# A change to a kernel

A Trainium2 kernel in raw Bass. Each change is traced through the code before it is run; then its result is given, and at the end why.

## The inputs

The reference program's inputs, by name, type and shape:

~~~text
x: float32 [64, 64, 128]
ctx_1024: float32 [64, 64, 128]
g_xattn: float32 [1]
g_ffn: float32 [1]
L0_xattn_ln1_g: float32 [128]
L0_xattn_ln1_b: float32 [128]
L0_xattn_ln2_g: float32 [128]
L0_xattn_ln2_b: float32 [128]
L0_xattn_Wq: float32 [128, 128]
L0_xattn_Wk: float32 [128, 128]
L0_xattn_Wv: float32 [128, 128]
L0_xattn_Wfc: float32 [128, 128]
L0_ffn_Wg: float32 [128, 8]
L0_ffn_Ws1: float32 [128, 256]
L0_ffn_Ws3: float32 [128, 256]
L0_ffn_Ws2: float32 [256, 128]
L0_ffn_We1: float32 [8, 128, 256]
L0_ffn_We3: float32 [8, 128, 256]
L0_ffn_We2: float32 [8, 256, 128]
~~~

## The kernel

This version passes the check below. Parts that the changes do not touch are left out, as marked.

~~~python
from contextlib import ExitStack
import concourse.bass as bass
from concourse import mybir
ALU = mybir.AluOpType
ACT = mybir.ActivationFunctionType
AX_X = mybir.AxisListType.X
F32 = mybir.dt.float32
F32R = mybir.dt.float32r
I32 = mybir.dt.int32
P = 128
EPS = 1e-5
def gated_attention_and_experts(nc, x, ctx_in, g_xattn, g_ffn, ln1_g, ln1_b, ln2_g, ln2_b,
                                wq, wk, wv, wfc, wg, ws1, ws3, ws2, we1, we3, we2, out, w_dram):
    B, L, D = x.shape
    E, _, F = we1.shape
    HEADS = 16
    HD = D // HEADS
    SCALE = float(HD) ** -0.5
    NT = B * L // P
    HG = HEADS // 4
    CG = HG * HD
    NE = E + 1
    FH = F // P
    CH = 4
    NC = NT // CH
    CT = CH * P
    UP = 2 * F
    EW = UP + FH * D
    WALL = NE * EW
    WSL = 2 * P
    SPLITS = WALL // WSL
    WS_FROM = NT - 1 - SPLITS
    T = B * L
    ROWS = CT
    SLOTS = (2 * T + E * (ROWS - 1)) // ROWS
    JMAX = T // ROWS
    DYN = SLOTS - E
    XROWS = (E - 1) * T + (DYN + 1) * ROWS
    XW = D + 2
    NOWHERE = 1000.0
    ZROWS = 8
    YROWS = 2 * T + SLOTS * ROWS
    XALL = -(-XROWS // (P * ZROWS)) * P * ZROWS
    WBUF = 3
    RING = 6
    XBUF = 4
    SHARED = NC
    BEFORE = 6
    LB = 4
    MVS = 4 * LB
    UNITS = SHARED + SLOTS
    GROUPS = [(0, 8), (8, 16), (16, 24), (24, 28), (28, 32)]
    NG = len(GROUPS)
    QW = 4 * HD
    QT = D // QW
    NHP = HEADS // 2
# ... lines 57 to 60 left out
    xs = nc.dram_tensor("expert_rows", (XALL, XW), F32).ap()
    ys = nc.dram_tensor("token_sums", (YROWS, D), F32).ap()
    with ExitStack() as stack:
        def sb(name, shape, dt=F32):
            return stack.enter_context(nc.sbuf_tensor(name, shape, dt))
        def sem(name):
            return stack.enter_context(nc.semaphore(name))
# ... lines 68 to 117 left out
        GT = max(z - a for a, z in GROUPS)
# ... lines 119 to 157 left out
        def by_tile(v):
            return v.rearrange("p (t e) -> p t e", e=E)
        ps = stack.enter_context(nc.psum_tensor("ps", [P, 8, 512], F32))
        p_in = ps[:, 0, 0:2 * D].rearrange("p (a d) -> p a d", a=2)
# ... lines 162 to 206 left out
        exp_done = sem("exp_done")
        prob_turned = sem("prob_turned")
        probT_done = sem("probT_done")
        o_ready = sem("o_ready")
        inv_done = sem("inv_done")
        attn_ready = sem("attn_ready")
        sums_ready = sem("sums_ready")
        fc_ready = sem("fc_ready")
        x2_ready = sem("x2_ready")
        stats2_done = sem("stats2_done")
        aggr2_done = sem("aggr2_done")
        xT_f32_ready = sem("xT_f32_ready")
        xn2_ready = sem("xn2_ready")
        xn2_turned = sem("xn2_turned")
        xT_lo_ready = sem("xT_lo_ready")
        w_hi_ready = sem("w_hi_ready")
        w_split = sem("w_split")
        logits_ready = sem("logits_ready")
        gate_exp = sem("gate_exp")
        route = sem("route")
        g_ready = sem("g_ready")
        u_ready = sem("u_ready")
        h_done = sem("h_done")
        h_hi_done = sem("h_hi_done")
        y_ready = sem("y_ready")
        silu_done = sem("silu_done")
        zeros_set = sem("zeros_set")
        rows_zero = sem("rows_zero")
        tables_ready = sem("tables_ready")
        table_step = sem("table_step")
        counted = sem("counted")
        ranked = sem("ranked")
        pos_ready = sem("pos_ready")
        totals_ready = sem("totals_ready")
        slots_ready = sem("slots_ready")
        scattered = sem("scattered")
        wbuf_in = [sem(f"wbuf{i}_in") for i in range(WBUF)]
        xrows_in = [sem(f"xrows{i}_in") for i in range(XBUF)]
        rows_turned = sem("rows_turned")
        rows_hi = sem("rows_hi")
        rows_lo = sem("rows_lo")
        low_done = sem("low_done")
        yT_ready = sem("yT_ready")
        y_turned = sem("y_turned")
        y_taken = sem("y_taken")
        ys_stored = [sem(f"ys{i}_stored") for i in range(2)]
        second_found = sem("second_found")
        scaled = sem("scaled")
        shares_ready = sem("shares_ready")
        got = [sem(f"got{c}") for c in range(NC)]
        first_added = sem("first_added")
        result_ready = sem("result_ready")
        block = stack.enter_context(nc.Block())
        FIRST, LAST = -3, NT + 5
        def attention_steps(step, first, unit):
            for t in range(FIRST, LAST + 1):
                step(t, t % 2)
                if t == NT:
                    first()
                if NT < t < LAST:
                    unit(t - NT - 1)
        EARLY = LAST - NT - 1
        def expert_units(unit):
            for n in range(EARLY, UNITS):
                unit(n)
        def within(i):
            return not isinstance(i, int) or 0 <= i < NT
        def reused(i, n=2):
            return not isinstance(i, int) or i >= n
        def up_bank(f, which):
            return 2 * (1 - f) + which
        def slot_of(n):
            return n - BEFORE if BEFORE <= n < BEFORE + SLOTS else None
        def chunk_of(n):
            return n if n < BEFORE else n - SLOTS
        def w_of(n, low):
            s = slot_of(n)
            if s is not None and s >= E:
                return (wbuf_lo if low else wbuf_hi)[:, (s - E) % WBUF, :]
            e = E if s is None else s
            return (w_lo if low else w_hi)[:, e * EW:(e + 1) * EW]
        def w_up(n, low, which, f):
            at = which * F + f * P
            return w_of(n, low)[:, at:at + P]
        def w_down(n, low, f):
            at = UP + f * D
            return w_of(n, low)[:, at:at + D]
        def x_chunk(n):
            return chunk_of(n) if slot_of(n) is None else slot_of(n) % 2
        def xT_tile(t, i):
            flat = t[:, :, :].rearrange("p c t -> p (c t)")
            return flat[:, i * P:(i + 1) * P] if isinstance(i, int) else flat[:, bass.ts(i, P)]
        def splits(t):
            return not isinstance(t, int) or WS_FROM <= t < WS_FROM + SPLITS
        def w_slice(t):
            t = t - WS_FROM
            return slice(t * WSL, (t + 1) * WSL) if isinstance(t, int) else bass.ts(t, WSL)
        GATE_STEP = [14, 22, 30, 34, None]
        COUNT_STEP = [16, 24, 32, 36, None]
        RANK_STEP = [17, 25, 33, 37, None]
        TAIL_UNIT = 4
        TURN_FROM = 1
        def turned_in(n):
            if n == BEFORE - 1:
                return [BEFORE, BEFORE + 1]
            return [n + 2] if n >= BEFORE and slot_of(n + 2) is not None else []
        def scatter_tiles(t):
            if 18 <= t < NT:
                return range(t - 18, t - 17)
            return {NT: [14], NT + 1: [15], NT + 2: [16, 17], NT + 3: [18, 19], NT + 4: [20, 21],
                    NT + 5: [22, 23]}.get(t, [])
        def x2_bank(t):
            return p_x2 if t <= NT else p_x2_turn if t == NT + 1 else p_x2_late
        IN_FROM = [0, 4, 8, 20]
        def stats_tiles(t):
            if t < 2:
                return {-2: [4, 5], -1: [6, 7], 0: [8, 9], 1: [10, 11]}.get(t, [])
            return [t + 10] if t + 10 < NT else []
        @block.sync
        def _(sp):
            for k, (i0, i1) in enumerate(zip(IN_FROM, IN_FROM[1:] + [NT])):
                sp.dma_start(c_sb[:, i0:i1, 0:D], ct[:, i0:i1, :]).then_inc(c_in[k], 16)
                sp.dma_start(x_sb[:, i0:i1, :], xt[:, i0:i1, :]).then_inc(x_in[k], 16)
                if k == 0:
                    sp.wait_ge(small_in, 16 * 7)
                    sp.wait_ge(w_in, 64)
            blocks = xs.rearrange("(n p r) d -> n p (r d)", p=P, r=ZROWS)
            def load_slice(j):
                if j >= RING:
                    sp.wait_ge(w_split, j - RING + 1)
                e, part = divmod(j, 3)
                if part < 2:
                    src = ((we1, we3)[part][e] if e < E else (ws1, ws3)[part])
                    to = w_raw[:, j % RING, :]
                else:
                    src = (we2[e] if e < E else ws2).rearrange("(h f) d -> f h d", f=P)
                    to = w_raw[:, j % RING, :].rearrange("p (h d) -> p h d", h=FH)
                sp.dma_start(to, src).then_inc(w_slice_in[j % RING], 16)
            def clear_rows(n):
                sp.dma_start(blocks[n], zeros[:, :]).then_inc(rows_zero, 16)
            for j in range(SPLITS):
                load_slice(j)
                if j == RING - 1:
                    sp.wait_ge(zeros_set, 2)
                if j >= RING:
                    for n in range(4 * (j - RING), 4 * (j - RING) + 4):
                        if n < XALL // (P * ZROWS):
                            clear_rows(n)
            def load_rows(s):
                at = s * T if s < E else sp.value_load(slot_row[0:1, s - E:s - E + 1], min_val=0, max_val=XROWS - ROWS)
                if s >= XBUF:
                    sp.wait_ge(rows_lo, s - XBUF + 1)
                rows = xs[at:at + ROWS, :] if s < E else xs[bass.ds(at, ROWS), :]
                sp.dma_start(xrows[:, s % XBUF, :, :].rearrange("p k d -> p (k d)"),
                             rows.rearrange("(p r) d -> p (r d)", p=P)).then_inc(xrows_in[s % XBUF], 16)
            def load_weights(s):
                b = (s - E) % WBUF
                e = sp.value_load(slot_w[0:1, s - E:s - E + 1], min_val=0, max_val=(E - 1) * EW)
                if s - E >= WBUF:
                    sp.wait_ge(y_ready, BEFORE + s - WBUF + 1)
                for to, of in ((wbuf_hi, w_hi), (wbuf_lo, w_lo)):
                    sp.dma_start(to[:, b, :].bitcast(F32), of[:, bass.ds(e, EW)].bitcast(F32)).then_inc(wbuf_in[b], 16)
            sp.wait_ge(w_split, SPLITS)
            sp.wait_ge(slots_ready, 1)
            for s in range(E, E + WBUF):
# ... lines 372 to 380 left out
            for m in range(2):
                sp.wait_ge(ys_stored[m], 64 * ((SLOTS + 1 - m) // 2))
            sp.wait_ge(y_ready, UNITS)
            for c in range(NC):
                for k, to in enumerate((got1, got2)):
# ... lines 386 to 394 left out
        def _(pool):
# ... lines 396 to 416 left out
            def tables():
# ... lines 418 to 422 left out
                pool.wait_ge(table_step, 1)
                pool.tensor_scalar(c_sb[:, :, D], c_sb[:, :, D], 1.0 / T, None, ALU.mult)
                pool.iota(nowhere[:, :, :], [[ROWS, SLOTS], [1, CH]], base=2 * T, channel_multiplier=CH,
                          allow_small_or_imprecise_dtypes=True)
# ... lines 427 to 444 left out
            def scatter(i):
                pool.wait_ge(pos_ready, 1 + [i < z for _, z in GROUPS].index(True))
                if i == 0:
                    pool.wait_ge(rows_zero, 16 * (XALL // (P * ZROWS)))
                for k in range(2):
                    pool.indirect_dma_start(out=xs, out_offset=bass.IndirectOffsetOnAxis(pos[:, k, i:i + 1], 0),
                                            in_=c_sb[:, i, :], in_offset=None).then_inc(scattered, 16)
            def scale_first(k, part):
                o = slice(k * LB % MVS, k * LB % MVS + LB)
                one = scale_in[:, o, 1]
                at = k * SC + 1
                if part == 0:
                    pool.wait_ge(aggr_done, (k + 1) * LB)
                    if k > 0:
                        pool.wait_ge(scale_ready, k)
                    pool.tensor_tensor(var_eps[:, :, :], mv[:, o, :, 1], eps[:, :, :], ALU.add).then_inc(scale_step, 1)
                    pool.wait_ge(scale_step, at + 1)
                    pool.tensor_tensor(one, var_eps[:, :, 1], minus_half[:, :, 1], ALU.pow).then_inc(scale_step, 1)
                if part == 1:
                    pool.wait_ge(scale_step, at + 2)
                    pool.tensor_tensor(var_x[:, :], mv[:, o, 1, 1], one, ALU.mult).then_inc(scale_step, 1)
                    pool.wait_ge(scale_step, at + 3)
                    pool.tensor_tensor(var_x[:, :], var_x[:, :], one, ALU.mult).then_inc(scale_step, 1)
                    pool.wait_ge(scale_step, at + 4)
                    pool.tensor_tensor(var_x[:, :], var_x[:, :], eps[:, :, 0], ALU.add).then_inc(scale_step, 1)
                if part == 2:
                    pool.wait_ge(scale_step, at + 5)
                    pool.tensor_tensor(rstd_b[:, :], var_x[:, :], minus_half[:, :, 0], ALU.pow).then_inc(scale_step, 1)
                    pool.wait_ge(scale_step, at + 6)
                    pool.tensor_tensor(one, rstd_b[:, :], one, ALU.mult).then_inc(scale_step, 1)
                if part == 3:
                    pool.wait_ge(scale_step, at + 7)
                    pool.tensor_tensor(scale_in[:, o, 0], var_eps[:, :, 0], minus_half[:, :, 0],
                                       ALU.pow).then_inc(scale_ready, 1)
            SC = 7
            def step(t, b):
                m = 1 - b
                i = t + 1
                if within(i):
                    pool.wait_ge(k_out, i + 1)
                    if reused(i):
                        pool.wait_ge(s_ready, i - 1)
                    shape = [P, 2, HG, L]
                    pool.tensor_tensor(k_mask[:, m, :, :, :],
                                       k_st[:, m, :, :].unsqueeze(2).broadcast_to(shape),
                                       head_mask[:, :].unsqueeze(1).unsqueeze(3).broadcast_to(shape),
                                       ALU.mult).then_inc(k_masked, 1)
                i = t - 4
                if within(i):
                    pool.wait_ge(var2_done, i + 1)
                    pool.tensor_tensor(rstd2[:, b:b + 1], var2_eps[:, b:b + 1], minus_half[:, 0, 0:1],
                                       ALU.pow).then_inc(scale2_ready, 1)
                i = t - 5
                if within(i):
                    pool.wait_ge(xT_f32_ready, i + 1)
                    pool.tensor_tensor(xT_tile(xT_lo, i), xT_f32[:, m, :], xT_tile(xT_hi, i).bitcast(F32),
                                       ALU.subtract).then_inc(xT_lo_ready, 1)
                if splits(t):
                    pool.wait_ge(w_hi_ready, t - WS_FROM + 1)
                    s = w_slice(t)
                    pool.tensor_tensor(w_lo[:, s], w_raw[:, (t - WS_FROM) % RING, :], w_hi[:, s].bitcast(F32),
                                       ALU.subtract).then_inc(w_split, 1)
                if t == 0:
                    for part in range(4):
                        scale_first(1, part)
                if t >= 2 and (t + 6) // LB < NT // LB:
                    scale_first((t + 6) // LB, (t + 6) % LB)
                if t == 0:
                    tables()
                for i in scatter_tiles(t):
                    scatter(i)
            def scatter_sums(n):
                s = slot_of(n)
                pool.wait_ge(y_taken, n + 1)
                for k in range(CH):
                    pool.indirect_dma_start(out=ys, out_offset=bass.IndirectOffsetOnAxis(y_at[:, s, k:k + 1], 0),
                                            in_=yrows[:, s % 2, k * D:(k + 1) * D], in_offset=None).then_inc(
                                                ys_stored[s % 2], 16)
            def unit(n):
                if n == TAIL_UNIT:
                    for i in range(24, 28):
                        scatter(i)
                if n == TAIL_UNIT + 1:
                    for i in range(28, 32):
                        scatter(i)
                if n >= TURN_FROM and slot_of(n - 1) is not None:
                    scatter_sums(n - 1)
            for part in range(4):
                scale_first(0, part)
            attention_steps(step, lambda: None, unit)
            expert_units(unit)
        @block.scalar
        def _(act):
            for t, src in ((wq_sb, wq), (wk_sb, wk), (wv_sb, wv), (wfc_sb, wfc)):
                act.dma_start(t[:, :], src).then_inc(w_in, 16)
            for k, src in enumerate((ln1_g, ln1_b, ln2_g, ln2_b)):
                act.dma_start(ln_sb[:, k:k + 1], src.rearrange("(d a) -> d a", a=1)).then_inc(small_in, 16)
            for k, src in enumerate((g_xattn, g_ffn)):
                act.dma_start(gate_raw[:, k:k + 1], src.partition_broadcast(P)).then_inc(small_in, 16)
            act.dma_start(wg_raw[:, :], wg).then_inc(small_in, 16)
            act.wait_ge(small_in, 16 * 7)
            act.activation(gate[:, :], gate_raw[:, :], ACT.Tanh).then_inc(gate_ready, 1)
            def gate_exponentials(g):
                t0, t1 = GROUPS[g]
                if g > 0:
                    act.wait_ge(pos_ready, g)
                act.wait_ge(logits_ready, t1)
                act.activation(by_tile(gate_tmp[:, 0, 0:(t1 - t0) * E]), p_logit[:, t0:t1, :], ACT.Exp,
                               scale=-1.0).then_inc(gate_exp, 1)
            def step(t, b):
                m = 1 - b
                i = t - 1
                if within(i):
                    act.wait_ge(s_shifted, i + 1)
                    act.activation(prob[:, m, :, :], prob[:, m, :, :], ACT.Exp, scale=SCALE).then_inc(exp_done, 1)
                if within(t):
                    if isinstance(t, int) and t == 0:
                        act.wait_ge(v_static, 2)
                    if reused(t):
                        act.wait_ge(o_ready, t - 1)
                    for s in range(2):
                        r = slice(L * s, L * s + L)
                        last = act.activation(v_st[r, b, :, :, 0:3:2, HD * s:HD * s + HD].rearrange("p a j u d -> p (a j) u d"),
                                              p_v[r, :, :, :].rearrange("p a (j u) d -> p (a j) u d", u=2), ACT.Copy)
                    last.then_inc(v_out, 1)
                i = t + 1
                if within(i):
                    act.wait_ge(norm_turned, i + 1)
                    if reused(i):
                        act.wait_ge(qv_ready, i - 1)
                    act.activation(sT[:, m, :], p_in[:, 0, :], ACT.Identity, bias=ln_sb[:, 1:2], scale=ln_sb[:, 0:1])
                    act.activation(tT[:, m, :], p_in[:, 1, :], ACT.Identity, bias=ln_sb[:, 3:4],
                                   scale=ln_sb[:, 2:3]).then_inc(sT_ready, 1)
                if within(t + 1):
                    act.wait_ge(k_ready, t + 2)
                if t in GATE_STEP:
                    gate_exponentials(GATE_STEP.index(t))
                i = t + 1
                if within(i):
                    if reused(i):
                        act.wait_ge(k_masked, i - 1)
                    act.activation(k_st[:, m, :, :].rearrange("p s k -> p (s k)"), p_k, ACT.Copy).then_inc(k_out, 1)
                i = t - 1
                if within(i):
                    for half in range(2):
                        act.wait_ge(prob_turned, i * 2 + half + 1)
                        if reused(i) and half == 0:
                            act.wait_ge(o_ready, i - 1)
                        pairs = slice(half * NHP // 2, (half + 1) * NHP // 2)
                        act.activation(probT[:, m, pairs, :].rearrange("p h q -> p (h q)"), p_pT[:, half, :],
                                       ACT.Copy).then_inc(probT_done, 1)
                i = t + 1
                if within(i):
                    act.wait_ge(qv_ready, i + 1)
                    if reused(i):
                        act.wait_ge(s_ready, i - 1)
                    act.activation(qT[:, m, :], p_q, ACT.Copy).then_inc(q_out, 1)
                i = t - 5
                if within(i):
                    act.wait_ge(xn2_turned, i + 1)
                    act.activation(xT_tile(xT_hi, i), x2_bank(t), ACT.Copy)
                    if reused(i):
                        act.wait_ge(xT_lo_ready, i - 1)
                        act.wait_ge(logits_ready, i - 1)
                    act.activation(xT_f32[:, m, :], x2_bank(t), ACT.Copy).then_inc(xT_f32_ready, 1)
                if splits(t):
                    s = w_slice(t)
                    ring = (t - WS_FROM) % RING
                    act.wait_ge(w_slice_in[ring], 16 * ((t - WS_FROM) // RING + 1))
                    act.activation(w_hi[:, s], w_raw[:, ring, :], ACT.Copy).then_inc(w_hi_ready, 1)
            def silu(n):
                for f in range(FH):
                    act.wait_ge(g_ready, n * FH + f + 1)
                    if n > 0:
                        act.wait_ge(h_done, (n - 1) * FH + f + 1)
                    else:
                        act.wait_ge(o_ready, NT)
                    act.activation(act_g[:, f, :], ps[:, up_bank(f, 0), :], ACT.Silu).then_inc(silu_done, 1)
            def high(n):
                for f in range(FH):
                    act.wait_ge(h_done, n * FH + f + 1)
                    if n >= 2:
                        act.wait_ge(y_ready, n - 1)
                    act.activation(h_hi[:, n % 2, f, :], h[:, f, :], ACT.Copy).then_inc(h_hi_done, 1)
            def high_rows(n):
                act.wait_ge(rows_turned, slot_of(n) + 1)
                act.wait_ge(g_ready, (x_chunk(n) + 1 if slot_of(n) < 2 else n - 1) * FH)
                act.activation(xT_hi[:, x_chunk(n), :], ps[:, 7, :], ACT.Copy).then_inc(rows_hi, 1)
            def take_sums(n):
                act.wait_ge(y_ready, n + 1)
                if n >= 2:
                    act.wait_ge(y_turned, n - 1)
                act.activation(yT[:, n % 2, :], ps[:, 4 + n % 2, :], ACT.Copy).then_inc(yT_ready, 1)
            def unit(n):
                if n == 0:
                    high(0)
                if n == TAIL_UNIT:
                    gate_exponentials(NG - 1)
                if n == BEFORE - 1:
                    take_sums(n)
                    for slot in turned_in(n):
                        high_rows(slot)
                    silu(n + 1)
                    high(n + 1)
                    return
                if n + 1 < UNITS:
                    silu(n + 1)
                    for slot in turned_in(n):
                        high_rows(slot)
                    high(n + 1)
                take_sums(n)
            def scale_sums():
                for c in range(NC):
                    act.wait_ge(got[c], 16 * 2)
                    if c == 0:
                        act.wait_ge(shares_ready, 1)
                    for i in range(c * CH, (c + 1) * CH):
                        last = act.activation(got1[:, i, :], got1[:, i, :], ACT.Copy, scale=top1[:, i:i + 1])
                    last.then_inc(scaled, 1)
            attention_steps(step, lambda: silu(0), unit)
            expert_units(unit)
            scale_sums()
        @block.vector
        def _(dve):
            dve.memset(v_st[:, :, :, :, :, :], 0.0)
            dve.memset(head_ones[:, :, :], 0.0).then_inc(v_static, 1)
            dve.wait_ge(v_static, 1)
            for s in range(2):
                last = dve.memset(head_ones[L * s:L * s + L, 0:3:2, HD * s:HD * s + HD], 1.0)
            last.then_inc(v_static, 1)
            count = [0]
            def then(instruction):
                count[0] += 1
                instruction.then_inc(route, 1)
                dve.wait_ge(route, count[0])
            def routing(g, part):
                t0, t1 = GROUPS[g]
                tiles, m = slice(t0, t1), t1 - t0
                full = [P, m, E]
                gt, gt2, pick1, pick2, key = (by_tile(gate_tmp[:, k, 0:m * E]) for k in range(5))
                late = order[:, :].unsqueeze(1).broadcast_to(full)
                def spread(v):
                    return v.unsqueeze(2).broadcast_to(full)
                def turned(v):
                    return v[:, 0:E * m].rearrange("p (e t) -> p t e", e=E)
                def pick(scores, top, picked):
                    then(dve.tensor_tensor(key, scores, spread(top), ALU.is_equal))
                    then(dve.tensor_tensor(key, key, late, ALU.mult))
                    then(dve.tensor_reduce(rank[:, tiles], key, AX_X, ALU.max))
                    then(dve.tensor_tensor(picked, key, spread(rank[:, tiles]), ALU.is_equal))
                if part == 0:
                    if g == 0:
                        then(dve.tensor_scalar(gate3[:, :], gate[:, 1:2], 1.0 / 3.0, None, ALU.mult))
                        dve.wait_ge(tables_ready, 1)
                        dve.wait_ge(consts_ready, 2)
                    dve.wait_ge(gate_exp, g + 1)
                    then(dve.tensor_scalar(gt, gt, 1.0, None, ALU.add))
                    then(dve.reciprocal(gt, gt))
                    then(dve.tensor_reduce(top1[:, tiles], gt, AX_X, ALU.max))
                if part == 1:
                    pick(gt, top1[:, tiles], pick1)
                if part == 2:
                    dve.tensor_scalar(c_sb[:, tiles, D + 1], rank[:, tiles], -1.0, float(E + 1), ALU.mult, ALU.add)
                    then(dve.scalar_tensor_tensor(out=gt2, in0=pick1, scalar=-4.0, in1=gt, op0=ALU.mult, op1=ALU.add))
                    then(dve.tensor_reduce(top2[:, tiles], gt2, AX_X, ALU.max))
                if part == 3:
                    pick(gt2, top2[:, tiles], pick2)
                if part == 4:
                    if g > 0:
                        dve.wait_ge(ranked, g)
                    then(dve.tensor_tensor(turned(chosen), pick1, pick2, ALU.add))
                    then(dve.tensor_tensor_scan(out=so_far[:, 0:E * m], data0=begins[m][:, :],
                                                data1=chosen[:, 0:E * m], initial=0.0, op0=ALU.mult, op1=ALU.add))
                    sums = so_far[:, 0:E * m].rearrange("p (e t) -> p e t", e=E)[:, :, m - 1]
                    dve.tensor_tensor(carry[:, g + 1, :], carry[:, g, :], sums, ALU.add).then_inc(counted, 1)
            def places(g):
                t0, t1 = GROUPS[g]
                tiles, m = slice(t0, t1), t1 - t0
                both = [P, 2, m, E]
                picks = gate_tmp[:, 2:4, 0:m * E].rearrange("p k (t e) -> p k t e", e=E)
                at = gate_tmp[:, 0:2, 0:m * E].rearrange("p k (t e) -> p k t e", e=E)
                dve.wait_ge(ranked, g + 1)
                then(dve.tensor_tensor(at, p_rank[:, 0:E * m].rearrange("p (e t) -> p t e", e=E).unsqueeze(1)
                                       .broadcast_to(both), picks, ALU.mult))
                then(dve.tensor_reduce(place_of[:, :, 0:m], at, AX_X, ALU.add))
                dve.tensor_copy(pos[:, :, tiles], place_of[:, :, 0:m]).then_inc(pos_ready, 1)
            def shares():
                then(dve.tensor_tensor(share[:, :], top1[:, :], top2[:, :], ALU.add))
                then(dve.reciprocal(share[:, :], share[:, :]))
                then(dve.tensor_scalar(share[:, :], share[:, :], gate3[:, 0:1], None, ALU.mult))
                dve.tensor_tensor(top1[:, :], top1[:, :], share[:, :], ALU.mult)
                dve.tensor_tensor(top2[:, :], top2[:, :], share[:, :], ALU.mult).then_inc(shares_ready, 1)
            def slot_table():
                def over(v, shape, axis):
                    return v.unsqueeze(axis).broadcast_to(shape)
                dve.wait_ge(totals_ready, 1)
                then(dve.tensor_tensor(cmp_j[:, :, :], over(p_totals, [P, E, JMAX - 1], 2),
# ... lines 742 to 753 left out
                then(dve.tensor_tensor(slot_at[:, :], slot_at[:, :], slot_c[:, :], ALU.subtract))
                dve.tensor_scalar(slot_row[:, :], slot_at[:, :], float(ROWS), None, ALU.mult).then_inc(slots_ready, 1)
            def normalise(i, b):
                if within(i):
                    dve.wait_ge(scale_ready, i // LB + 1)
                    if reused(i):
                        dve.wait_ge(norm_turned, i - 1)
                    o = i % MVS
                    dve.tensor_scalar(norm[:, b, 0, :], c_sb[:, i, 0:D], mv[:, o, 0, 0:1], scale_in[:, o, 0:1],
                                      ALU.subtract, ALU.mult)
                    dve.tensor_scalar(norm[:, b, 1, :], x_sb[:, i, :], mv[:, o, 1, 0:1], scale_in[:, o, 1:2],
                                      ALU.subtract, ALU.mult).then_inc(norm_ready, 1)
            def first_stats(tiles):
                for j, i in enumerate(tiles):
                    if i in IN_FROM:
                        dve.wait_ge(c_in[IN_FROM.index(i)], 16)
                        dve.wait_ge(x_in[IN_FROM.index(i)], 16)
                    if i >= 2:
                        dve.wait_ge(aggr_done, i - 1)
                    dve.bn_stats(stats[:, i % 2, 0, :], c_sb[:, i, 0:D])
                    dve.bn_stats(stats[:, i % 2, 1, :], x_sb[:, i, :]).then_inc(stats_done, 1)
            def first_aggregates(tiles):
                for i in tiles:
                    dve.wait_ge(stats_done, i + 1)
                    dve.bn_aggr(mv[:, i % MVS, 0, :], stats[:, i % 2, 0, :])
                    dve.bn_aggr(mv[:, i % MVS, 1, :], stats[:, i % 2, 1, :]).then_inc(aggr_done, 1)
            def step(t, b):
                m = 1 - b
                for g, last in enumerate(COUNT_STEP):
                    if last is not None and last - 1 <= t <= last:
                        for part in (range(0, 3) if t < last else range(3, 5)):
                            routing(g, part)
# ... lines 786 to 789 left out
                if within(t):
# ... lines 791 to 795 left out
                    if within(i):
                        dve.wait_ge(x2_ready, i + 1)
                        if reused(i, 1):
                            dve.wait_ge(aggr2_done, i)
# ... lines 800 to 802 left out
                elif within(i):
                    dve.wait_ge(x2_ready, i + 1)
                    dve.wait_ge(aggr2_done, i)
                if within(i):
# ... lines 807 to 820 left out
                if within(i):
                    if isinstance(i, int) and i == 0:
                        dve.wait_ge(gate_ready, 1)
                    dve.scalar_tensor_tensor(out=x_sb[:, i, :], in0=p_out, scalar=gate[:, 0:1], in1=x_sb[:, i, :],
                                             op0=ALU.mult, op1=ALU.add).then_inc(x2_ready, 1)
                if within(t - 3):
                    dve.wait_ge(stats2_done, t - 2)
# ... lines 828 to 843 left out
                if within(i):
                    dve.wait_ge(aggr2_done, i + 1)
                    dve.tensor_scalar(var2_eps[:, m:m + 1], mv2[:, m, 1:2], EPS, None, ALU.add).then_inc(var2_done, 1)
            def hidden(n):
                for f in range(FH):
                    dve.wait_ge(u_ready, n * FH + f + 1)
                    dve.wait_ge(silu_done, n * FH + f + 1)
                    if n > 0:
                        dve.wait_ge(low_done, (n - 1) * FH + f + 1)
                    dve.tensor_tensor(h[:, f, :], ps[:, up_bank(f, 1), :], act_g[:, f, :], ALU.mult).then_inc(h_done, 1)
                for f in range(FH):
                    dve.wait_ge(h_hi_done, n * FH + f + 1)
                    if n >= 2:
                        dve.wait_ge(y_ready, n - 1)
                    dve.tensor_tensor(h_lo[:, n % 2, f, :], h[:, f, :], h_hi[:, n % 2, f, :].bitcast(F32),
                                      ALU.subtract).then_inc(low_done, 1)
# ... lines 860 to 865 left out
                                         scalar=float(s + 1) if s < E else slot_e[:, s - E:s - E + 1],
                                         in1=xrows[:, s % XBUF, :, D], op0=ALU.not_equal,
                                         op1=ALU.add).then_inc(second_found, 1)
                dve.wait_ge(rows_hi, s + 1)
                c = x_chunk(n)
                dve.tensor_tensor(xT_lo[:, c, :], ps[:, 7, :], xT_hi[:, c, :].bitcast(F32), ALU.subtract)
                dve.wait_ge(second_found, s + 1)
                dve.scalar_tensor_tensor(out=y_at[:, s, :], in0=second[:, s % 2, :], scalar=float(T),
                                         in1=nowhere[:, s, :], op0=ALU.mult, op1=ALU.min).then_inc(rows_lo, 1)
            def add_sums(n):
                dve.wait_ge(y_turned, n + 1)
                s = slot_of(n)
                if s is None:
                    c = chunk_of(n)
                    to = x_sb[:, c * CH:(c + 1) * CH, :].rearrange("p t d -> p (t d)")
                    dve.scalar_tensor_tensor(out=to, in0=ps[:, 6, :], scalar=gate3[:, 0:1], in1=to, op0=ALU.mult,
                                             op1=ALU.add).then_inc(y_taken, 1)
                else:
                    if s >= 2:
                        dve.wait_ge(ys_stored[s % 2], 64 * (s // 2))
                    dve.tensor_copy(yrows[:, s % 2, :], ps[:, 6, :]).then_inc(y_taken, 1)
            def unit(n):
                if n == TAIL_UNIT:
                    for part in range(5):
                        routing(NG - 1, part)
                if n == TAIL_UNIT + 1:
                    places(NG - 1)
                    slot_table()
                if n == BEFORE:
                    shares()
                if n == BEFORE - 1:
                    add_sums(n - 1)
                for slot in turned_in(n):
                    low_rows(slot)
                if n + 1 < UNITS:
                    hidden(n + 1)
                if n >= TURN_FROM and n != BEFORE - 1:
                    add_sums(n - 1)
            def combine():
                for c in range(NC):
                    dve.wait_ge(got[c], 16 * 2)
                    if c == 0:
                        dve.wait_ge(y_taken, UNITS)
                    for i in range(c * CH, (c + 1) * CH):
                        last = dve.scalar_tensor_tensor(out=x_sb[:, i, :], in0=got2[:, i, :], scalar=top2[:, i:i + 1],
                                                        in1=x_sb[:, i, :], op0=ALU.mult, op1=ALU.add)
                    last.then_inc(first_added, 1)
                    dve.wait_ge(first_added, c + 1)
                    dve.wait_ge(scaled, c + 1)
                    o = slice(c * CH, (c + 1) * CH)
                    dve.tensor_tensor(x_sb[:, o, :], x_sb[:, o, :], got1[:, o, :], ALU.add).then_inc(result_ready, 1)
            for i in range(0, LB, 2):
                first_stats([i, i + 1])
                first_aggregates([i, i + 1])
            attention_steps(step, lambda: hidden(0), unit)
            expert_units(unit)
            add_sums(UNITS - 1)
            combine()
        @block.tensor
        def _(pe):
            pe.wait_ge(consts_ready, 1)
            pe.wait_ge(w_in, 64)
            def count_before(g):
                t0, t1 = GROUPS[g]
                m = (t1 - t0) * E
                pe.wait_ge(counted, g + 1)
                pe.matmul(p_rank[:, 0:m], not_before[:, :], chosen[:, 0:m], start=True, stop=False)
                pe.matmul(p_rank[:, 0:m], ones[:, :], so_far[:, 0:m], start=False, stop=False)
                pe.matmul(p_rank[:, 0:m].rearrange("p (e t) -> p e t", e=E), ones[:, :],
                          carry[:, g, :].unsqueeze(2).broadcast_to([P, E, t1 - t0]), start=False,
                          stop=True).then_inc(ranked, 1)
            def step(t, b):
                m = 1 - b
                if t == NT:
                    pe.wait_ge(w_split, SPLITS)
                    pe.wait_ge(xT_lo_ready, 2 * CH)
                    pe.wait_ge(s_shifted, NT)
                    up_half(0, 0)
                i = t + 1
                if within(t):
                    pe.wait_ge(q_out, t + 1)
                    pe.wait_ge(k_masked, t + 1)
                    if reused(t, 1):
                        pe.wait_ge(s_shifted, t)
                def scores(part, done):
                    for g in range(2):
                        for s in range(2):
                            c = slice(CG * (2 * g + part), CG * (2 * g + part) + CG)
                            o = slice(L * s, L * s + L)
                            last = pe.matmul(ps[o, 2 + g, HG * L * part:HG * L * (part + 1)], qT[c, b, o],
                                             k_mask[c, b, s, :, :].rearrange("p h k -> p (h k)"), start=True, stop=True)
                    last.then_inc(done, 1)
                if within(t):
                    scores(0, half_scored)
                if within(i):
                    if within(t - 6):
                        pe.wait_ge(xT_f32_ready, t - 5)
                    if reused(i, 1):
                        pe.wait_ge(sT_ready, i)
                    pe.wait_ge(norm_ready, i + 1)
                    pe.transpose(p_in[:, 0, :], norm[:, m, 0, :], ident[:, :])
                    pe.transpose(p_in[:, 1, :], norm[:, m, 1, :], ident[:, :]).then_inc(norm_turned, 1)
                if within(t):
                    pe.wait_ge(half_scored, t + 1)
                    scores(1, s_ready)
                if within(t - 3) or within(t - 6):
                    pe.wait_ge(x2_ready, min(t - 2, NT) if isinstance(t, int) else t - 2)
                i = t - 6
                if within(i):
# ... lines 975 to 1045 left out
            def up_half(n, f):
                c = x_chunk(n)
                for which, done in ((1, u_ready), (0, g_ready)):
                    if n > 0:
                        pe.wait_ge(h_done if which else silu_done, (n - 1) * FH + f + 1)
                    o = ps[:, up_bank(f, which), :]
                    pe.matmul(o, w_up(n, False, which, f), xT_hi[:, c, :], start=True, stop=False)
                    pe.matmul(o, w_up(n, False, which, f), xT_lo[:, c, :], start=False, stop=False)
                    pe.matmul(o, w_up(n, True, which, f), xT_hi[:, c, :], start=False, stop=True).then_inc(done, 1)
            def up(n):
                s = slot_of(n)
                if s is None:
                    pe.wait_ge(xT_lo_ready, (chunk_of(n) + 1) * CH)
                else:
                    pe.wait_ge(rows_lo, s + 1)
                    if s >= E:
                        pe.wait_ge(wbuf_in[(s - E) % WBUF], 32 * ((s - E) // WBUF + 1))
                for f in range(FH):
                    up_half(n, f)
            def down(n):
                m = n % 2
                for f in range(FH):
                    pe.wait_ge(low_done, n * FH + f + 1)
                    if f == 0 and n >= 2:
                        pe.wait_ge(yT_ready, n - 1)
                    o = ps[:, 4 + m, :]
                    hi = h_hi[:, m, f, :]
                    pe.matmul(o, w_down(n, False, f), hi, start=f == 0, stop=False)
                    pe.matmul(o, w_down(n, True, f), hi, start=False, stop=False)
                    last = pe.matmul(o, w_down(n, False, f), h_lo[:, m, f, :], start=False, stop=f == FH - 1)
                last.then_inc(y_ready, 1)
            def turn_rows(n):
                s = slot_of(n)
                pe.wait_ge(xrows_in[s % XBUF], 16 * (s // XBUF + 1))
                if s > 0:
                    pe.wait_ge(rows_lo, s)
                else:
                    pe.wait_ge(slots_ready, 1)
                for k in range(CH):
                    last = pe.transpose(ps[:, 7, k * P:(k + 1) * P], xrows[:, s % XBUF, k, 0:D], ident[:, :])
                last.then_inc(rows_turned, 1)
            def turn_sums(n):
                pe.wait_ge(yT_ready, n + 1)
                if n == 0:
                    pe.wait_ge(xT_f32_ready, NT - 3)
                else:
                    pe.wait_ge(y_taken, n)
                for k in range(CH):
                    last = pe.transpose(ps[:, 6, k * P:(k + 1) * P], yT[:, n % 2, k * P:(k + 1) * P], ident[:, :])
                last.then_inc(y_turned, 1)
            def first():
                pe.wait_ge(xT_f32_ready, NT - 4)
                up_half(0, 1)
            def unit(n):
                if n == TAIL_UNIT + 1:
                    pe.wait_ge(gate_exp, NG)
                    pe.wait_ge(counted, NG)
                    pe.matmul(p_totals, ones[:, :], carry[:, NG, :], start=True, stop=True).then_inc(totals_ready, 1)
                    count_before(NG - 1)
                if n == BEFORE - 1:
                    down(n)
                    turn_sums(n - 1)
                for slot in turned_in(n):
                    turn_rows(slot)
                if n + 1 < UNITS:
                    up(n + 1)
                if n != BEFORE - 1:
                    down(n)
                    if n >= TURN_FROM:
                        turn_sums(n - 1)
            attention_steps(step, first, unit)
            expert_units(unit)
            turn_sums(UNITS - 1)
_INS = ['x', 'ctx_1024', 'g_xattn', 'g_ffn', 'L0_xattn_ln1_g', 'L0_xattn_ln1_b', 'L0_xattn_ln2_g', 'L0_xattn_ln2_b',
        'L0_xattn_Wq', 'L0_xattn_Wk', 'L0_xattn_Wv', 'L0_xattn_Wfc', 'L0_ffn_Wg', 'L0_ffn_Ws1', 'L0_ffn_Ws3',
        'L0_ffn_Ws2', 'L0_ffn_We1', 'L0_ffn_We3', 'L0_ffn_We2']
_OUTS = [((64, 64, 128), 'float32')]
def kernel(**inputs):
    import numpy as _np
    import concourse.bacc as _bacc
    from concourse import mybir as _mybir
    from concourse.bass_utils import run_bass_kernel_spmd as _run
    nc = _bacc.Bacc("TRN2", target_bir_lowering=False, num_devices=1)
    arrays, args = {}, []
    for name in _INS:
        a = _np.ascontiguousarray(inputs[name])
        arrays[f"in_{name}_dram"] = a
        args.append(nc.dram_tensor(f"in_{name}_dram", a.shape, _mybir.dt.from_np(a.dtype), kind="ExternalInput").ap())
    for i, (shape, dtype) in enumerate(_OUTS):
        dt = _mybir.dt.from_np(_np.dtype(dtype))
        args.append(nc.dram_tensor(f"out_{i}_dram", shape, dt, kind="ExternalOutput").ap())
    args.append(nc.dram_tensor("routing_weights", (32, 8, 128), _mybir.dt.float32).ap())
    gated_attention_and_experts(nc, *args)
    r = _run(nc, [arrays], core_ids=[0])
    got = tuple(r.results[0][f"out_{i}_dram"] for i in range(len(_OUTS)))
    return got[0]
~~~

## The check

Each version is built for the chip and then run in the instruction-level simulator with its race detector on. The run must end, and the outputs must be finite and agree with the reference within bounds. A version can fail by a data race, a semaphore race, a deadlock, NaN or inf, wrong values, a read of memory that it has not written, or a refusal by the build. The simulator fills memory that was never written with NaN and refuses most reads of bytes that still belong to an earlier tile.

## Change 1, to the kernel above

~~~diff
--- before.py
+++ after.py
@@ -258,16 +258,13 @@
         result_ready = sem("result_ready")
         block = stack.enter_context(nc.Block())
         FIRST, LAST = -3, NT + 5
-        def attention_steps(step, first, unit):
+        def attention_steps(step, first):
             for t in range(FIRST, LAST + 1):
                 step(t, t % 2)
                 if t == NT:
                     first()
-                if NT < t < LAST:
-                    unit(t - NT - 1)
-        EARLY = LAST - NT - 1
         def expert_units(unit):
-            for n in range(EARLY, UNITS):
+            for n in range(UNITS):
                 unit(n)
         def within(i):
             return not isinstance(i, int) or 0 <= i < NT
@@ -304,7 +301,7 @@
         GATE_STEP = [14, 22, 30, 34, None]
         COUNT_STEP = [16, 24, 32, 36, None]
         RANK_STEP = [17, 25, 33, 37, None]
-        TAIL_UNIT = 4
+        TAIL_UNIT = 0
         TURN_FROM = 1
         def turned_in(n):
             if n == BEFORE - 1:
@@ -313,8 +310,7 @@
         def scatter_tiles(t):
             if 18 <= t < NT:
                 return range(t - 18, t - 17)
-            return {NT: [14], NT + 1: [15], NT + 2: [16, 17], NT + 3: [18, 19], NT + 4: [20, 21],
-                    NT + 5: [22, 23]}.get(t, [])
+            return {NT: [14], NT + 1: [15], NT + 2: [16], NT + 3: [17], NT + 4: [18], NT + 5: [19]}.get(t, [])
         def x2_bank(t):
             return p_x2 if t <= NT else p_x2_turn if t == NT + 1 else p_x2_late
         IN_FROM = [0, 4, 8, 20]
@@ -522,7 +518,7 @@
                                                 ys_stored[s % 2], 16)
             def unit(n):
                 if n == TAIL_UNIT:
-                    for i in range(24, 28):
+                    for i in range(20, 28):
                         scatter(i)
                 if n == TAIL_UNIT + 1:
                     for i in range(28, 32):
@@ -531,7 +527,7 @@
                     scatter_sums(n - 1)
             for part in range(4):
                 scale_first(0, part)
-            attention_steps(step, lambda: None, unit)
+            attention_steps(step, lambda: None)
             expert_units(unit)
         @block.scalar
         def _(act):
@@ -578,6 +574,8 @@
                 if within(t + 1):
                     act.wait_ge(k_ready, t + 2)
                 if t in GATE_STEP:
+                    if t > NT:
+                        act.wait_ge(x2_ready, NT)
                     gate_exponentials(GATE_STEP.index(t))
                 i = t + 1
                 if within(i):
@@ -635,9 +633,10 @@
                 if n >= 2:
                     act.wait_ge(y_turned, n - 1)
                 act.activation(yT[:, n % 2, :], ps[:, 4 + n % 2, :], ACT.Copy).then_inc(yT_ready, 1)
+            def first():
+                silu(0)
+                high(0)
             def unit(n):
-                if n == 0:
-                    high(0)
                 if n == TAIL_UNIT:
                     gate_exponentials(NG - 1)
                 if n == BEFORE - 1:
@@ -661,7 +660,7 @@
                     for i in range(c * CH, (c + 1) * CH):
                         last = act.activation(got1[:, i, :], got1[:, i, :], ACT.Copy, scale=top1[:, i:i + 1])
                     last.then_inc(scaled, 1)
-            attention_steps(step, lambda: silu(0), unit)
+            attention_steps(step, first)
             expert_units(unit)
             scale_sums()
         @block.vector
@@ -917,7 +916,7 @@
             for i in range(0, LB, 2):
                 first_stats([i, i + 1])
                 first_aggregates([i, i + 1])
-            attention_steps(step, lambda: hidden(0), unit)
+            attention_steps(step, lambda: hidden(0))
             expert_units(unit)
             add_sums(UNITS - 1)
             combine()
@@ -1113,7 +1112,7 @@
                     down(n)
                     if n >= TURN_FROM:
                         turn_sums(n - 1)
-            attention_steps(step, first, unit)
+            attention_steps(step, first)
             expert_units(unit)
             turn_sums(UNITS - 1)
 _INS = ['x', 'ctx_1024', 'g_xattn', 'g_ffn', 'L0_xattn_ln1_g', 'L0_xattn_ln1_b', 'L0_xattn_ln2_g', 'L0_xattn_ln2_b',
~~~

### Trace

1. Hunks in order.
- `attention_steps` loses its `unit` argument and the call at `NT < t < LAST`. `EARLY` goes, and `expert_units` runs `range(UNITS)`. The four engine programs that call `attention_steps` are touched.
- `TAIL_UNIT` goes from 4 to 0: last-group exponentials, routing, ranks, totals, slot table and the final scatters.
- `scatter_tiles`: steps NT..NT+5 now give 14, 15, 16, 17, 18, 19.
- Pool `unit`: scatters 20..27 at the tail unit instead of 24..27. Its call drops `unit`.
- ACT: `wait_ge(x2_ready, NT)` is added before `gate_exponentials` when `t > NT`.
- ACT: `high(0)` moves from unit 0 into `first()`, behind `silu(0)`.
- The ACT, DVE and PE calls are adapted.

2. Sizes. B*L = 4096, so T = 4096, NT = 32 and LAST = 37. CH = 4, so NC = 8 and ROWS = 512. If E is 8, SLOTS = (8192 + 8*511)//512 = 23 and UNITS = 31. Formerly units 0..3 ran after steps 33..36 and unit 4 followed step 37. Now units 0..30 all follow step 37. Each unit still runs once on each engine, so totals such as `y_ready` = UNITS and `y_taken` = UNITS are unchanged.

3. Does every tile get scattered once? Steps 18..31 give tiles 0..13, steps 32..37 give 14..19, unit 0 gives 20..27 and unit 1 gives 28..31. That is 32 tiles and 64 increments of 16 on `scattered`, as before. Tile 16 at step 34 waits `pos_ready` 3, from `places(2)` at `RANK_STEP` 33. Tiles 24..27 wait for 4 (`RANK_STEP` 37), and 28..31 wait for 5, set by DVE unit 1. Pool does nothing behind the waits for 4 and 5 that DVE unit 0 or 1 needs: `low_rows` first appears at n = 5 and the splits ended at step 30. Closed by the `pos_ready` wait in `scatter`.

4. Can `first()` on ACT lock up? `silu(0)` waits `g_ready` 1 and 2 and `o_ready` 32. `up_half(0, 0)` opens PE step 32, and `up_half(0, 1)` follows it after `xT_f32_ready` 28. ACT step 32 handles i = 27, giving 28, before its `first()`. `high(0)` then waits `h_done` 1 and 2. DVE `hidden(0)` issues both in its first loop, needing only `u_ready` and `silu_done`. Its second loop waits `h_hi_done` 1 and 2, now supplied at once by `high(0)`. ACT no longer runs step 33 in between, so the dependency gets shorter. `h_hi[:, 0]` has no earlier reader, and `h` is written before `h_done`. No cycle appears.

5. Is `wait_ge(x2_ready, NT)` at ACT step 34 reachable? PE step t waits `x2_ready` t-2, and DVE step t waits `stats2_done` t-2 for tile t-3, which itself waits `x2_ready` i+1. This indicates that x2 of tile t-2 is made in DVE step t, so 32 arrives in step 33. ACT step 34 comes after every ACT product of step 33, so DVE step 33 is not blocked by it. Formerly ACT had passed `h_done` 3 and 4 in `high(1)`, which DVE issued after all of step 33. The explicit wait restores the p_out-read ordering that was lost.

6. Tail on unit 0. ACT: `gate_exponentials(4)` waits `pos_ready` 4 and `logits_ready` 32. The first comes from DVE step 37, the second from PE with i = t-6 = 31 at step 37. Both precede unit 0 on their engines. DVE: `routing(4)` waits `gate_exp` 5 and `ranked` 4, and issues `counted` 5. ACT then runs `silu(1)`, `high(1)`, `take_sums(0)`. PE runs `up(1)` (`h_done`/`silu_done` 1 and 2 exist) and `down(0)` (`low_done` 1 and 2 exist). DVE `hidden(1)` is fed by `up(1)`, `silu(1)` and `high(1)`. Closes.

7. Tail on unit 1. PE waits `gate_exp` 5 and `counted` 5, both from unit 0, then writes p_totals and `count_before(4)`. DVE `places(4)` waits `ranked` 5 and `slot_table` waits `totals_ready`, both issued before PE `up(2)`. DVE then runs `hidden(2)` and `add_sums(0)`, while PE ends in `turn_sums(0)`, which needs `yT_ready` 1 from ACT unit 0. No cycle. The rest of `slot_table` is left out.

8. Can `turn_sums(0)` overwrite something DVE reads in unit 1? It fills bank 6 and waits only `yT_ready` 1 and `xT_f32_ready` 29. DVE may then be in `places(4)` or `slot_table`, reading p_rank and p_totals. Their bank declarations are left out. In the passing code logit 28, from step 34, survived `turn_sums(2)` in bank 6 and `down(3)` in bank 5 until unit 4. It also survived `down(2)` (bank 4) and `up` (banks 0 to 3). This points to bank 7 for p_logit, and probably for p_rank and p_totals. The next visible writer of bank 7 in the units is `turn_rows(6)` at n = 5, behind `slots_ready` 1. So the moved `turn_sums(0)` does not hit them.

9. Does removing the units free a bank pair on the late steps? DVE `places(3)` at step 37 formerly came after `hidden(4)`, hence after ACT step 36. Now it waits only `ranked` 4. If p_x2_late shares p_rank's bank, the ACT copy or PE transpose of tile 31 could overlap that read, and the Trainium skill's PSUM page makes two engines on one bank and quadrant an error even for reads. The bank of p_x2_late and the position of `count_before` in PE `step` are left out. The printed lines neither prove nor exclude it, so a residual risk stays.

10. Do the down and sum banks lose an order? `down(0)` into bank 4, formerly after step 33, now starts after step 37, so PE's own step writes are all earlier. Readers: ACT and DVE finish x2 and tile reads before PE step 37's logits, by `xT_f32_ready` 32 as the logits operands require (the wait itself is left out). `down(2)` keeps `yT_ready` 1, and `turn_sums(n)` keeps `y_taken` n. The up banks keep their `h_done` and `silu_done` waits.

11. SBUF writes moved later: `add_sums(0)` adds into `x_sb` tiles 0..3, whose last readers in the steps are long past. `act_g`, `h`, `h_hi` and `yT` keep all their waits. `gate_tmp` for group 4 is rewritten behind `pos_ready` 4. `c_sb` column D+1 for group 4 is written before `pos_ready` 5, which the scatter waits for. `turned_in` still starts at n = 5, and SP waits on counts that are still reached.

12. Weighing. Semaphore counts, trip counts and queue orders all close, and deadlock is ruled out on the printed lines. The riskiest new access is the ACT read of p_logit at step 34, closed by `act.wait_ge(x2_ready, NT)`. The one open place is the bank shared around `places(3)`, which would be a data race if it exists. The forecast is a pass with that reservation.

Verdict before the run: it passes the check (chance of passing: 69 in 100).

### Result

The version passed the check. It also gave the right result on a Trainium2 chip.

## Why change 1 passed

A near version deadlocked:

~~~text
DeadlockException: Deadlock detected!
simulate(): machine quiescent with 9 timeline(s) still parked — deadlock:
  Core 0: ACT waits for DVE, DVE waits for ACT.
  Core 0: ACT is stuck at I-2523 (EventSemaphore, just before kernel.py:548): pos_ready (Sem174) is 2 and must be >= 3. DVE I-4281 (TensorCopy, kernel.py:726) would add 1, but comes 8 instructions after I-4267, where DVE is stuck; 2 more instructions would add to it.
  Core 0: DVE is stuck at I-4267 (TensorTensor, kernel.py:854): h_hi_done (Sem165) is 0 and must be >= 1. ACT I-2541 (Activation, kernel.py:624) would add 1, but comes 12 instructions after I-2523, where ACT is stuck; 61 more instructions would add to it.
[cut]
~~~

From that version to this one:

~~~diff
--- before.py
+++ after.py
@@ -575,4 +575,6 @@
                     act.wait_ge(k_ready, t + 2)
                 if t in GATE_STEP:
+                    if t > NT:
+                        act.wait_ge(x2_ready, NT)
                     gate_exponentials(GATE_STEP.index(t))
                 i = t + 1
@@ -632,7 +634,8 @@
                     act.wait_ge(y_turned, n - 1)
                 act.activation(yT[:, n % 2, :], ps[:, 4 + n % 2, :], ACT.Copy).then_inc(yT_ready, 1)
+            def first():
+                silu(0)
+                high(0)
             def unit(n):
-                if n == 0:
-                    high(0)
                 if n == TAIL_UNIT:
                     gate_exponentials(NG - 1)
@@ -658,5 +661,5 @@
                         last = act.activation(got1[:, i, :], got1[:, i, :], ACT.Copy, scale=top1[:, i:i + 1])
                     last.then_inc(scaled, 1)
-            attention_steps(step, lambda: silu(0))
+            attention_steps(step, first)
             expert_units(unit)
             scale_sums()
~~~

The place most open to breaking is the handshake between `hidden(0)` on DVE and `high(0)` on ACT. DVE calls `hidden(0)` at step NT = 32, and its second loop waits `h_hi_done` 1. Only `high(0)` supplies that.

In the near version ACT ran only `silu(0)` at step 32 and left `high(0)` to unit 0, now after step 37. At step 34, `gate_exponentials(3)` waits `pos_ready` 3, which `places(2)` gives at DVE step 33, behind `hidden(0)`. The message names both ends: ACT stuck with `pos_ready` at 2, DVE stuck with `h_hi_done` at 0, and each awaited increment later on the other stuck queue.

Here `first()` runs `silu(0)` and then `high(0)`, and `attention_steps(step, first)` places it after ACT step 32. `high(0)` needs only `h_done` 1 and 2, which the first loop of `hidden(0)` issues before any `h_hi_done` wait. DVE then reaches `places(2)`.

In the earlier passing kernel unit 0, with `high(0)`, ran after step 33, before ACT's step-34 wait. The deciding rule comes from the code and the message: a wait must not precede, on its queue, the increment that the supplier of that wait needs.

The trace in hindsight. The forecast was right. Step 4 decided it: it followed `silu(0)`, `high(0)` and both loops of `hidden(0)` and found no cycle, though it did not set out the `pos_ready` 3 cycle that a later `high(0)` would cause. Step 8 inferred bank 7 for p_logit and p_rank, step 9 left p_x2_late open, and step 10 relied on an unseen wait; all three rested on left-out lines. The simulator pass shows no detected conflict around `places(3)` in its run; the correct chip result shows no harm there, but neither prints the bank layout.

To carry over. When per-unit work is moved out of an interleaved step loop, check each half of a two-engine handshake left inside the loop: its partner must still be issued before the partner engine's next wait on work queued behind that half.
